# A change to a kernel

A Trainium2 kernel in raw Bass. Each change is traced through the code before it is run; then its result is given, and at the end why.

## The inputs

From the reference program:

~~~python
kernel_name = 'mk_conv_preact_d2_conv_nchw128_3c73a5'
~~~

The reference program's inputs, by name, type and shape:

~~~text
x: float32 [8, 128, 256, 256]
L0_conv_theta_s: float32 [128, 2]
L0_conv_w_dw: float32 [128]
L0_conv_w_pw: float32 [128, 128]
L1_conv_w_c1: float32 [128, 512]
L1_conv_b_c1: float32 [128]
L1_conv_bn1_g: float32 [128]
L1_conv_bn1_b: float32 [128]
L1_conv_dw_w: float32 [128, 1, 3, 3]
L1_conv_dw_b: float32 [128]
L1_conv_gn_g: float32 [128]
L1_conv_gn_b: float32 [128]
L1_conv_pw1_w: float32 [128, 128]
L1_conv_pw1_b: float32 [128]
L1_conv_pw2_w: float32 [128, 128]
L1_conv_pw2_b: float32 [128]
L1_conv_w_c2: float32 [512, 128]
L1_conv_b_c2: float32 [512]
L1_conv_bn2_g: float32 [512]
L1_conv_bn2_b: float32 [512]
~~~

## The kernel

This version passes the check below. Parts that the changes do not touch are left out, as marked.

~~~python
from contextlib import ExitStack
import concourse.bass as bass
from concourse import mybir
F32 = mybir.dt.float32
BF16 = mybir.dt.bfloat16
ALU = mybir.AluOpType
ACT = mybir.ActivationFunctionType
P = 128
B, H, W = 8, 256, 256
HH, HW = H // 2, W // 2
G = 4
BANK = 512
ROWS = 8
CH = ROWS * W
NCH = H // ROWS
SLOTS = 4
NG = NCH // SLOTS
HC = CH // 4
TROWS = 8
# ... lines 20 to 31 stand in the diff
LEAD = 8
assert HC == BANK and NCH % SLOTS == 0 and TILE == 2 * BANK
def preact_kernel(nc, x, theta_s, w_dw, w_pwT, w_c1T, b_c1, bn1_g, bn1_b, dw_w, dw_b, gn_g, gn_b,
                  pw1_wT, pw1_b, pw2_wT, pw2_b, w_c2T, b_c2, bn2_g, bn2_b, out):
    y1_dram = nc.dram_tensor("y1_dram", (B * NT, P, TILE), F32, kind="Internal").ap()
    h2_dram = nc.dram_tensor("h2_dram", (B * NT, P, TILE), F32, kind="Internal").ap()
    with ExitStack() as ctx:
        def sb(name, shape, dt=F32):
            return ctx.enter_context(nc.sbuf_tensor(name, shape, dt))
        def sem(name):
            return ctx.enter_context(nc.semaphore(name))
        ident = sb("ident", [P, P])
        group_mean = sb("group_mean", [P, P])
        all_mean = sb("all_mean", [P, P])
# ... lines 46 to 58 stand in the diff
        bpw1 = sb("bpw1", [P, 1])
        pw2T = sb("pw2T", [P, P])
        bpw2 = sb("bpw2", [P, 1])
# ... lines 62 to 70 left out
        mom = small[:, 0:2]
        gmom = small[:, 2:4]
        gmom_x = small[:, 38:40]
        var, std, rstd, tmp = (small[:, k:k + 1] for k in range(4, 8))
        scale0, scale0r, q0, bias0 = (small[:, k:k + 1] for k in range(8, 12))
        pad_u = small[:, 12:13]
        q1, bias1, h_scale, h_bias = (small[:, k:k + 1] for k in range(13, 17))
        ln_scale, ln_shift, bias_pw1, h2_mean = (small[:, k:k + 1] for k in range(17, 21))
# ... lines 79 to 105 stand in the diff
        x1_buf = [cut(CH) for _ in range(2)]
        ahead = [cut(CH) for _ in range(SLOTS)]
        x1_in = [cut(CH) for _ in range(SLOTS)]
# ... lines 109 to 130 stand in the diff
            return ring[:, 1 + s * ROWS - above:1 + (s + 1) * ROWS + below, :]
        params_in = sem("params_in")
        passed = sem("passed")
        consts_made = sem("consts_made")
        setup_done = sem("setup_done")
        primed = sem("primed")
        dve_step = sem("dve_step")
        mom_ready, gmom_ready = sem("mom_ready"), sem("gmom_ready")
        var_ready, std_ready = sem("var_ready"), sem("std_ready")
        vec_ready, vec_done = sem("vec_ready"), sem("vec_done")
        shift_ready, c1_ready = sem("shift_ready"), sem("c1_ready")
        bn1_ready, ln_ready, bn2_ready = sem("bn1_ready"), sem("ln_ready"), sem("bn2_ready")
# ... lines 143 to 145 left out
        x1_loaded = [sem(f"x1_loaded{s}") for s in range(SLOTS)]
        bias0_ready = sem("bias0_ready")
        u_up, v_done = sem("u_up"), sem("v_done")
        dw_acc, warmed = sem("dw_acc"), sem("warmed")
        y_added, y_ready = sem("y_added"), sem("y_ready")
        y1_loaded = [sem(f"y1_loaded{k}") for k in range(2)]
        h2_loaded = [sem(f"h2_loaded{k}") for k in range(2)]
        x_counted, x_summed = sem("x_counted"), sem("x_summed")
# ... lines 154 to 176 stand in the diff
                  (bc2[:, :], b_c2), (bn2[:, 0, :], bn2_g), (bn2[:, 1, :], bn2_b)]
        def wait_alone(eng, value, *sems):
            for s_ in sems:
                eng.wait_ge(s_, value)
            eng.sem_inc(passed, 1)
        block = ctx.enter_context(nc.Block())
        @block.sync
        def _(sp):
# ... lines 185 to 189 left out
            def load_ring(b, g, s, first=False, last=False):
                t = b * NCH + g * SLOTS + s
                above, below = int(s == 0 and not first), int(s == SLOTS - 1 and not last)
# ... lines 193 to 238 left out
            with sp.Fori(0, NG) as g:
                for s in range(SLOTS):
                    load_x1(B - 1, g, s)
# ... lines 242 to 267 stand in the diff
                    if s % 2 == 0:
                        sp.wait_ge(c2_done, nth(g * SLOTS + s, SLOTS - 1))
                        sp.dma_start(h2_in[s // 2], h2_dram[g * 2 + s // 2]).then_inc(h2_loaded[s // 2], 16)
# ... lines 271 to 273 left out
            for s in range(SLOTS):
                sp.wait_ge(out_stored[s], 16 * (B * NG))
        @block.gpsimd
        def _(pool):
# ... lines 278 to 285 left out
            pool.affine_select(out=groups, in_=groups, compare_op=ALU.is_ge, fill=0.0, base=0,
                               pattern=[[-G, P // G], [0, G]], channel_multiplier=1).then_inc(consts_made, 1)
# ... lines 288 to 293 stand in the diff
                        pool.wait_ge(y_ready, b * NCH + g * SLOTS + (s + 1))
                        pool.dma_start(out[b, :, bass.ds((g * SLOTS + s) * CH, CH)], y_buf[s],
# ... lines 296 to 302 stand in the diff
                act.sem_inc(counter, LEAD)
            def square_root(n):
                act.wait_ge(var_ready, n)
# ... lines 306 to 318 left out
            def take_x1(b, g, s, half, first):
# ... lines 320 to 327 left out
                total = sums_first[:, half, s:s + 1] if first else sums_x1[:, half, bass.ds(g * SLOTS + s, 1)]
                nc.scalar.activation(x1_buf[k][:, half * (CH // 2):(half + 1) * (CH // 2)], banks(half), ACT.Identity,
                                     bias=bias0, accum_out=total).then_inc(x1_ready, 1)
# ... lines 331 to 410 left out
            with act.Fori(0, NG) as g:
                for s in range(SLOTS):
# ... lines 413 to 492 stand in the diff
            act.wait_ge(bn2_ready, 1)
            def gelu_z(t, k):
                act.wait_ge(c2_done, nth(t))
                act.wait_ge(s_done, nth(t, 2))
                for q in range(4):
                    last = nc.scalar.activation(g_buf[k][:, q, :], ps[:, 4 * k + q, :], ACT.Gelu,
                                                bias=z_bias[:, q:q + 1], scale=z_scale[:, q:q + 1])
# ... lines 500 to 512 left out
            for t in range(B * NCH - 2, B * NCH):
                halve(t, t % SLOTS)
# ... lines 515 to 521 stand in the diff
                mm(ps_small[:, 0:2], weights[:, :], mom, start=True, stop=True).then_inc(gmom_ready, 1)
            def vector_product(n, weights, vec, ps_small=ps_small):
                pe.wait_ge(vec_ready, n)
                mm(ps_small[:, 4:5], weights, vec, start=True, stop=True).then_inc(vec_done, 1)
# ... lines 526 to 550 left out
            def prime(bank):
                return mm(ps[:, bank, :], ident[:, :], c2T[:, :, :], start=True, stop=True)
# ... lines 553 to 592 left out
            channel_means(2 * B, group_mean)
            vector_product(2 * B, c1T[:, 0, :], q1)
            pe.wait_ge(c1_ready, B)
# ... lines 596 to 680 stand in the diff
            mm(ps[:, 1, 0:P], h2_mean_row[:, 0, :], h2_mean_row[:, 1, :], start=True, stop=True).then_inc(cov_done, 1)
            pe.wait_ge(cov_ready, 3)
            mm(ps[:, 2, :], gram[:, 0:P], c2T[:, :, :], start=True, stop=True)
# ... lines 684 to 691 left out
            with pe.Fori(0, B * NG) as g:
                for s in range(SLOTS):
# ... lines 694 to 697 left out
                    for q in range(4):
                        last = mm(ps[:, 4 * k + q, :], c2T[:, q, :], h2_in[s // 2][:, k * HC:(k + 1) * HC],
                                  start=True, stop=True)
                    last.then_inc(c2_done, 1)
# ... lines 702 to 708 stand in the diff
                steps[0], steps[1] = base, 0
            def done(ins):
                steps[1] += 1
                ins.then_inc(dve_step, 1)
                dve.wait_ge(dve_step, steps[0] + steps[1])
            def refine(r, s, v):
                done(nc.vector.reciprocal(r, s))
                done(tt(s, r, r, ALU.mult))
# ... lines 717 to 729 stand in the diff
                refine(rstd, std, var)
            dve.wait_ge(params_in, 16 * len(PARAMS))
            dve.wait_ge(consts_made, CONSTS)
            start_steps(0)
            for axis, center, inverse, before, after in ((0, center_y, inv_center_y, up, down),
# ... lines 735 to 743 left out
                done(ts(after, tmp, 0.0, None, ALU.max))
                done(tt(after, after, inverse, ALU.mult))
# ... lines 746 to 762 stand in the diff
            assert steps[1] == SETUP_STEPS
            def count_x(b, g, s, pieces=range(DVE_PIECES)):
# ... lines 765 to 792 left out
            def group_variance(n, gm, ps_means):
                dve.wait_ge(gmom_ready, n)
                done(nc.vector.tensor_copy(gm, ps_means[:, 0:2]))
                done(stt(out=tmp, in0=gm[:, 0:1], scalar=gm[:, 0:1], in1=gm[:, 1:2],
                         op0=ALU.mult, op1=ALU.subtract))
                done(ts(tmp, tmp, 0.0, -1.0, ALU.min, ALU.mult))
                ts(var, tmp, EPS, None, ALU.add).then_inc(var_ready, 1)
            def group_root(n):
                dve.wait_ge(std_ready, n)
                refine(rstd, std, var)
# ... lines 803 to 931 left out
            dve.wait_ge(y1_counted, nth(B * NCH, 1))
# ... lines 933 to 935 left out
            done(tt(h_scale, bn1[:, 0:1], rstd, ALU.mult))
            done(tt(tmp, mom[:, 0:1], h_scale, ALU.mult))
# ... lines 938 to 1017 stand in the diff
                         op0=ALU.mult, op1=ALU.subtract))
# ... lines 1019 to 1040 stand in the diff
            nc.vector.tensor_copy(h2_mean_row[:, 1, :], ps[0:1, 0, 0:P]).then_inc(cov_ready, 1)
            dve.wait_ge(cov_done, 2)
            stt(out=gram[:, 0:P], in0=gram[:, 0:P], scalar=1.0 / count, in1=ps[:, 1, 0:P],
                op0=ALU.mult, op1=ALU.add).then_inc(cov_ready, 1)
# ... lines 1045 to 1049 left out
            ts(z_tmp, ps[:, 4, 0:4], 0.0, EPS, ALU.max, ALU.add).then_inc(var_ready, 1)
            dve.wait_ge(std_ready, 3 * B + 2)
            refine(z_scale, z_std[:, :], z_tmp)
# ... lines 1053 to 1060 stand in the diff
                k = s % 2
                even, odd = (g_buf[k][:, q::2, :].rearrange("p q (r c) -> p q r c", c=HW) for q in range(2))
                dve.wait_ge(g_ready, nth(t))
                tt(s_buf[k][:, :, :, 0, :], even, odd, ALU.add)
                tt(s_buf[k][:, :, :, 1, :], even, odd, ALU.subtract).then_inc(s_done, 1)
                dve.wait_ge(s_done, nth(t))
# ... lines 1067 to 1118 left out
~~~

## The check

Each version is built for the chip and then run in the instruction-level simulator with its race detector on. The run must end, and the outputs must be finite and agree with the reference within bounds. A version can fail by a data race, a semaphore race, a deadlock, NaN or inf, wrong values, a read of memory that it has not written, or a refusal by the build. The simulator fills memory that was never written with NaN and refuses most reads of bytes that still belong to an earlier tile.

## Change 1, to the kernel above

~~~diff
--- before.py
+++ after.py
@@ -20,12 +20,12 @@
 TILE = TROWS * HW
 NT = HH // TROWS
 ACT_TAP = (1, 1)
-PE_TAPS = [(0, 0), (0, 1)]
-DVE_TAPS = [(0, 2), (1, 0), (1, 2), (2, 0), (2, 1), (2, 2)]
-ADDS = len(DVE_TAPS) - 1
-DW_LAG = 2
-TAP_LAG = 3
-SQ_LAG = 4
+POOL_TAPS = [(1, 0), (1, 2), (0, 0)]
+DVE_TAPS = [(0, 1), (0, 2), (2, 0), (2, 1), (2, 2)]
+EARLY = 3
+TILES = B * NT
+RING = 20
+OLD_LAG = RING - 1
 DVE_PIECES = 3
 EPS = 1e-5
 TINY = 2.0 ** -30
@@ -46,13 +46,9 @@
         ones = sb("ones", [P, W])
         theta = sb("theta", [P, 2])
         wdw = sb("wdw", [P, 1])
-        pwT = sb("pwT", [P, P])
-        c1T = sb("c1T", [P, 4, P])
-        c1H = sb("c1H", [P, 4, P])
         bc1 = sb("bc1", [P, 1])
         bn1 = sb("bn1", [P, 2])
         taps = sb("taps", [P, 9])
-        tap_diag = sb("tap_diag", [P, len(PE_TAPS), P])
         bdw = sb("bdw", [P, 1])
         gn = sb("gn", [P, 2])
         pw1T = sb("pw1T", [P, P])
@@ -79,27 +75,19 @@
         z_mean, z_scale, z_bias = small[:, 21:25], small[:, 25:29], small[:, 29:33]
         pad_x = small[:, 37:38]
         z_tmp, z_std = small[:, 33:37], sb("z_std", [P, 4])
-        h2_mean_row = sb("h2_mean_row", [1, 2, P])
-        w_center = sb("w_center", [P, P])
-        w_right = sb("w_right", [P, P])
-        w_c1b = sb("w_c1b", [P, 4, P])
         w_pw1b = sb("w_pw1b", [P, P])
-        stats_x = sb("stats_x", [P, NCH * DVE_PIECES * 6])
-        sums_x = sb("sums_x", [P, 2, NCH])
         part = sb("part", [P, 2])
-        sums_x1 = sb("sums_x1", [P, 3, NCH])
-        sums_first = sb("sums_first", [P, 3, SLOTS])
-        stats_y1 = sb("stats_y1", [P, B * NCH * 6])
-        sums_o = sb("sums_o", [P, 2, NT * 2])
+        sums_o = sb("sums_o", [P, 2, NT])
         warm = sb("warm", [P, 1])
         gram = sb("gram", [P, P + 1])
-        cov_w = sb("cov_w", [P, 4, P])
-        arena = sb("arena", [P, 41300])
+        arena = sb("arena", [P, 49300])
         at = [0]
         def cut(n):
             at[0] += n
-            assert at[0] <= 41300
+            assert at[0] <= 49300
             return arena[:, at[0] - n:at[0]]
+        def four(block):
+            return block.rearrange("p (q n) -> p q n", q=4)
         ring = cut((SLOTS * ROWS + 2) * W).rearrange("p (r c) -> p r c", c=W)
         u_buf = [cut(ROWS * (W + 2)).rearrange("p (r c) -> p r c", c=W + 2) for _ in range(2)]
         v_buf = [cut(CH) for _ in range(2)]
@@ -109,22 +97,62 @@
         squares = cut(CH // 2).bitcast(BF16)
         x_copy, x_squares = (cut(BANK // 2).bitcast(BF16) for _ in range(2))
         y1_out = [cut(TILE) for _ in range(2)]
+        pwT, w_center, w_right = (cut(P) for _ in range(3))
+        c1T, c1H, w_c1b, bands = (four(cut(4 * P)) for _ in range(4))
+        stats_x = cut(NCH * DVE_PIECES * 6)
+        sums_x = cut(2 * NCH).rearrange("p (a n) -> p a n", a=2)
+        sums_x1 = cut(3 * NCH).rearrange("p (a n) -> p a n", a=3)
+        sums_first = cut(3 * SLOTS).rearrange("p (a n) -> p a n", a=3)
+        stats_y1 = cut(B * NCH * 6)
         at[0] = 0
-        h_pad = cut((HH + 2) * (HW + 2)).rearrange("p (r c) -> p r c", c=HW + 2)
-        o_all = cut(HH * HW).rearrange("p (r c) -> p r c", c=HW)
-        y1_in = o_in = [cut(TILE) for _ in range(2)]
-        a_buf = [cut(BANK) for _ in range(2)]
-        h2_buf = [cut(BANK) for _ in range(2)]
+        h_rows = cut((RING * TROWS + 2) * (HW + 2)).rearrange("p (r c) -> p r c", c=HW + 2)
+        o_ring = [cut(TILE) for _ in range(RING)]
+        y1_in = [cut(TILE) for _ in range(2)]
+        a_buf = cut(TILE)
         hT_buf = [cut(4 * (P + 1)).rearrange("p (k c) -> p k c", k=4) for _ in range(2)]
-        o_squares = cut(BANK // 2).bitcast(BF16)
+        o_squares = cut(TILE // 2).bitcast(BF16)
+        pool_a, pool_b, pool_sum = (cut(TILE) for _ in range(3))
         at[0] = 0
         h2_in = [cut(TILE) for _ in range(2)]
         g_buf = [cut(4 * HC).rearrange("p (q n) -> p q n", q=4) for _ in range(2)]
         s_buf = [cut(4 * HC).rearrange("p (n r a c) -> p n r a c", n=2, a=2, c=HW) for _ in range(2)]
         y_buf = [cut(CH) for _ in range(SLOTS)]
+        cov_w = four(cut(4 * P))
+        h2_mean_row = cut(2 * P)[0:1, :].rearrange("p (a n) -> p a n", a=2)
         ps = ctx.enter_context(nc.psum_tensor("ps", [P, 8, BANK], F32))
         ps_small = ps[:, 7, :]
         ps_small_x = ps[:, 7, 8:16]
+        ps_small_o = ps[:, 3, 400:408]
+        z_bank = ps[:, 0:2, :]
+        ps_gram = [ps[:, 3, 160 * r:160 * r + P + 1] for r in range(2)]
+        def dw(t):
+            return ps[:, 4 + 2 * (t % 2):6 + 2 * (t % 2), :].rearrange("p a (r c) -> p (a r) c", c=HW)
+        def flat(block):
+            return block.rearrange("p r c -> p (r c)")
+        def rows(block):
+            return block.rearrange("p (r c) -> p r c", c=HW)
+        def top(t, dy=1):
+            return 1 if dy == 0 and t % NT == 0 else 0
+        def end(t, dy=1):
+            return TROWS - 1 if dy == 2 and t % NT == NT - 1 else TROWS
+        def h_tile(t, dy=1, dx=1):
+            r = 1 + t % RING * TROWS + dy - 1
+            return h_rows[:, r + top(t, dy):r + end(t, dy), dx:dx + HW]
+        def tap_weight(dy, dx):
+            return taps[:, 3 * dy + dx:3 * dy + dx + 1]
+        def tap_order(s):
+            late = [(s - 2, i) for i in range(EARLY, len(DVE_TAPS) + 1)]
+            early = [(s - 1, i) for i in range(EARLY)]
+            return [(t, i) for pair in zip(late, early) for t, i in pair if 0 <= t < TILES]
+        TAP_COUNT = {}
+        for s_ in range(TILES + 2):
+            for t_, i_ in tap_order(s_):
+                TAP_COUNT[t_, i_] = len(TAP_COUNT) + 1
+        def o_made(t):
+            return TAP_COUNT[t, len(DVE_TAPS)]
+        def norm_step(s):
+            return (s - NT - 2) // NT if s >= NT + 2 and (s - 2) % NT == 0 and s < TILES + NT else None
+        POOL_OPS = 2 * len(POOL_TAPS) - 1
         def banks(half):
             return ps[:, 2 * half:2 * half + 2, :].rearrange("p a n -> p (a n)")
         def slot(s, above=0, below=0):
@@ -154,23 +182,22 @@
         x_in_psum, u_done = sem("x_in_psum"), sem("u_done")
         conv_done, x1_ready, sq_done = sem("conv_done"), sem("x1_ready"), sem("sq_done")
         c1_done, y1_ready, y1_counted = sem("c1_done"), sem("y1_ready"), sem("y1_counted")
-        h_ready, dw_put, dw_done, dw_taken, o_squared = sem("h_ready"), sem("dw_put"), sem("dw_done"), sem("dw_taken"), sem("o_squared")
+        h_ready, dw_put, o_squared = sem("h_ready"), sem("dw_put"), sem("o_squared")
+        pool_step, w_ready = sem("pool_step"), sem("w_ready")
         pw1_done, a_ready, pw2_done, h2_ready = sem("pw1_done"), sem("a_ready"), sem("pw2_done"), sem("h2_ready")
         hT_done, hT_ready = sem("hT_done"), sem("hT_ready")
         gram_done, gram_added = sem("gram_done"), sem("gram_added")
         c2_done, g_ready, s_done = sem("c2_done"), sem("g_ready"), sem("s_done")
         x1_stored = [sem(f"x1_stored{k}") for k in range(2)]
         y1_stored = [sem(f"y1_stored{k}") for k in range(2)]
-        h2_stored = [sem(f"h2_stored{k}") for k in range(2)]
+        h2_stored = [sem(f"h2_stored{k}") for k in range(4)]
         out_stored = [sem(f"out_stored{s}") for s in range(SLOTS)]
         def nth(t, back=0):
             return t + (1 + LEAD - back)
         def final(b):
             return isinstance(b, int) and b == B - 1
         CONSTS = 7
-        def adds(b, j):
-            return b * (NT * 2 * ADDS) + j * (2 * ADDS)
-        PARAMS = [(theta[:, :], theta_s), (wdw[:, :], w_dw), (pwT[:, :], w_pwT), (c1T[:, :, :], w_c1T),
+        PARAMS = [(theta[:, :], theta_s), (wdw[:, :], w_dw), (pwT, w_pwT), (c1T[:, :, :], w_c1T),
                   (bc1[:, :], b_c1), (bn1[:, 0:1], bn1_g), (bn1[:, 1:2], bn1_b), (taps[:, :], dw_w),
                   (bdw[:, :], dw_b), (gn[:, 0:1], gn_g), (gn[:, 1:2], gn_b), (pw1T[:, :], pw1_wT),
                   (bpw1[:, :], pw1_b), (pw2T[:, :], pw2_wT), (bpw2[:, :], pw2_b), (c2T[:, :, :], w_c2T),
@@ -242,26 +269,19 @@
             for k in range(2):
                 sp.wait_ge(y1_stored[k], 16 * (B * NT // 2) + 16)
             sp.wait_ge(bn1_ready, 1)
-            def planes_step(b, i, new, old):
-                for k in range(2):
-                    j = i * 2 + k
-                    if new:
-                        sp.wait_ge(h_ready, nth(b * NT + j, 2))
-                        sp.dma_start(y1_in[k], y1_dram[b * NT + j]).then_inc(y1_loaded[k], 16)
-                    if old:
-                        for half in range(2):
-                            sp.wait_ge(h2_ready, nth((b - 1) * (2 * NT) + j * 2 + half))
-                            sp.dma_start(h2_dram[(b - 1) * NT + j, :, half * BANK:(half + 1) * BANK], h2_buf[half]
-                                         ).then_inc(h2_stored[half], 16)
-            def planes(b, new=True, old=True):
-                with sp.Fori(0, NT // 2) as i:
-                    planes_step(b, i, new, old)
-            planes(0, old=False)
-            with sp.Fori(1, B) as b:
-                planes(b)
-            planes(B, new=False)
-            for k in range(2):
-                sp.wait_ge(h2_stored[k], 16 * (B * NT) + 16)
+            for s in range(TILES + OLD_LAG):
+                q = s - OLD_LAG
+                if s < TILES:
+                    if s >= 2:
+                        sp.wait_ge(h_ready, nth(s - 2))
+                    sp.dma_start(y1_in[s % 2], y1_dram[s]).then_inc(y1_loaded[s % 2], 16)
+                if q >= 0:
+                    sp.wait_ge(h2_ready, nth(q))
+                    if q >= 4:
+                        sp.wait_ge(h2_stored[q % 4], 16 * (q // 4))
+                    sp.dma_start(h2_dram[q], o_ring[q % RING]).then_inc(h2_stored[q % 4], 16)
+            for k in range(4):
+                sp.wait_ge(h2_stored[k], 4 * TILES)
             sp.wait_ge(bn2_ready, 1)
             def load_output_group(g):
                 for s in range(SLOTS):
@@ -288,6 +308,29 @@
             pool.wait_ge(consts_made, 6)
             pool.affine_select(out=groups, in_=groups, compare_op=ALU.is_ge, fill=0.0, base=G - 1,
                                pattern=[[G, P // G], [0, G]], channel_multiplier=-1).then_inc(consts_made, 1)
+            def pool_tap(out, t, tap):
+                dy, dx = tap
+                pool.tensor_scalar(rows(out)[:, top(t, dy):end(t, dy), :], h_tile(t, dy, dx), tap_weight(dy, dx), 0.0,
+                                   ALU.mult, ALU.add).then_inc(pool_step, 1)
+            for t in range(TILES):
+                n = t * POOL_OPS
+                pool.wait_ge(h_ready, nth(t))
+                if t:
+                    pool.wait_ge(pool_step, n - 2)
+                pool_tap(pool_b, t, POOL_TAPS[1])
+                if t:
+                    pool.wait_ge(pool_step, n)
+                pool_tap(pool_a, t, POOL_TAPS[0])
+                if t:
+                    pool.wait_ge(dw_acc, o_made(t - 1))
+                pool.wait_ge(pool_step, n + 2)
+                pool.tensor_tensor(pool_sum, pool_a, pool_b, ALU.add).then_inc(pool_step, 1)
+                pool.wait_ge(pool_step, n + 3)
+                pool_tap(pool_a, t, POOL_TAPS[2])
+                pool.wait_ge(pool_step, n + 4)
+                first, last = top(t, POOL_TAPS[2][0]) * HW, end(t, POOL_TAPS[2][0]) * HW
+                pool.tensor_tensor(pool_sum[:, first:last], pool_sum[:, first:last], pool_a[:, first:last],
+                                   ALU.add).then_inc(pool_step, 1)
             with pool.Fori(0, B) as b:
                 with pool.Fori(0, NG) as g:
                     for s in range(SLOTS):
@@ -296,7 +339,7 @@
                                        accum_op=ALU.add).then_inc(out_stored[s], 16)
         @block.scalar
         def _(act):
-            for stored in x1_stored + y1_stored + h2_stored:
+            for stored in x1_stored + y1_stored:
                 act.sem_inc(stored, 16)
             for counter in (x_summed, x_in_psum, x1_ready, sq_done, y1_ready, h_ready, dw_put,
                             a_ready, hT_ready, o_squared, g_ready):
@@ -413,80 +456,71 @@
                     make_y1(B - 1, g, s)
             square_root(2 * B + 1)
             act.wait_ge(bn1_ready, 1)
-            def square_o(b, j):
-                for half in range(2):
-                    act.wait_ge(dw_acc, adds(b, j) + ((ADDS - 1) * 2 + half + 1))
-                    act.wait_ge(o_squared, nth(b * (2 * NT) + j * 2 + half, 1))
-                    nc.scalar.activation(o_squares, o_all[:, bass.ds(j * TROWS + 4 * half, 4), :]
-                                         .rearrange("p r c -> p (r c)"), ACT.Square,
-                                         accum_out=sums_o[:, 1, bass.ds(j * 2 + half, 1)]).then_inc(o_squared, 1)
-            def make_h(b, j, k, count, old):
-                if old:
-                    act.wait_ge(h2_ready, nth((b - 1) * (2 * NT) + j * 2 + 1))
-                act.wait_ge(y1_loaded[k], count * 16 + b * (8 * NT))
-                nc.scalar.activation(h_pad[:, bass.ds(j * TROWS + 1, TROWS), 1:HW + 1],
-                                     y1_in[k].rearrange("p (r c) -> p r c", c=HW), ACT.Gelu,
-                                     bias=h_bias, scale=h_scale).then_inc(h_ready, 1)
-            def copy_hT(b, j):
-                for half in range(2):
-                    act.wait_ge(hT_done, nth(b * (2 * NT) + j * 2 + half))
-                    act.wait_ge(gram_done, nth(b * NT + j, 1))
-                    nc.scalar.activation(hT_buf[half][:, :, 0:P],
-                                         ps[:, 4 + half, :].rearrange("p (k c) -> p k c", k=4),
-                                         ACT.Copy).then_inc(hT_ready, 1)
-            def put_tap(b, j):
-                dy, dx = ACT_TAP
-                for half in range(2):
-                    act.wait_ge(h_ready, nth(b * NT + j))
-                    wait_alone(act, nth(b * (2 * NT) + j * 2 + half, 2), dw_taken)
-                    nc.scalar.activation(ps[:, 6 + half, :].rearrange("p (r c) -> p r c", c=HW),
-                                         h_pad[:, bass.ds(j * TROWS + (4 * half + dy), 4), dx:dx + HW],
-                                         ACT.Copy, scale=taps[:, 3 * dy + dx:3 * dy + dx + 1]).then_inc(dw_put, 1)
-            def planes_step(b, i, new, old):
-                for k in range(2):
-                    j = i * 2 + k
-                    first = isinstance(j, int) and j == 0
-                    n = (b - 1) * (2 * NT) + j * 2
-                    if new and not first:
-                        make_h(b, j - 1, 1 - k, i + k, old)
-                    if old:
-                        for half in range(2):
-                            act.wait_ge(pw1_done, nth(n + half))
-                            act.wait_ge(pw2_done, nth(n + half, 2))
-                            nc.scalar.activation(a_buf[half], ps[:, half, :], ACT.Gelu,
-                                                 bias=bias_pw1).then_inc(a_ready, 1)
-                    if old and not first:
-                        copy_hT(b - 1, j - 1)
-                    if new and not (isinstance(j, int) and j < SQ_LAG):
-                        square_o(b, j - SQ_LAG)
-                    if new and not first:
-                        put_tap(b, j - 1)
+            def make_h(t):
+                p = t % RING
+                if t >= RING:
+                    act.wait_ge(h2_ready, nth(t - RING))
+                act.wait_ge(y1_loaded[t % 2], 16 * (t // 2) + 16)
+                y1 = rows(y1_in[t % 2])
+                if p == 0 and t % NT:
+                    nc.scalar.activation(h_rows[:, RING * TROWS + 1, 1:HW + 1], y1[:, 0, :], ACT.Gelu,
+                                         bias=h_bias, scale=h_scale)
+                if p == RING - 1 and t % NT != NT - 1:
+                    nc.scalar.activation(h_rows[:, 0, 1:HW + 1], y1[:, TROWS - 1, :], ACT.Gelu,
+                                         bias=h_bias, scale=h_scale)
+                nc.scalar.activation(h_tile(t), y1, ACT.Gelu, bias=h_bias, scale=h_scale).then_inc(h_ready, 1)
+            def make_a(q):
+                act.wait_ge(pw1_done, nth(q))
+                if q % NT == 0:
+                    act.wait_ge(ln_ready, q // NT + 1)
+                if q:
+                    act.wait_ge(pw2_done, nth(q - 1))
+                nc.scalar.activation(a_buf, z_bank.rearrange("p a n -> p (a n)"), ACT.Gelu,
+                                     bias=bias_pw1).then_inc(a_ready, 1)
+            def copy_hT(q, half):
+                n = q * 2 + half
+                act.wait_ge(hT_done, nth(n))
+                if q:
+                    act.wait_ge(gram_done, nth(n - 2))
+                nc.scalar.activation(hT_buf[half][:, :, 0:P], ps[:, 2, :].rearrange("p (k c) -> p k c", k=4),
+                                     ACT.Copy).then_inc(hT_ready, 1)
+            def put_tap(t):
+                act.wait_ge(h_ready, nth(t))
+                if t >= 2:
+                    act.wait_ge(dw_acc, o_made(t - 2))
+                nc.scalar.activation(dw(t), h_tile(t, *ACT_TAP), ACT.Copy,
+                                     scale=tap_weight(*ACT_TAP)).then_inc(dw_put, 1)
+            def square_o(t):
+                m = t % NT
+                act.wait_ge(dw_acc, o_made(t))
+                if m == 0 and t:
+                    act.wait_ge(mom_ready, 2 * B + t // NT)
+                if t:
+                    act.wait_ge(o_squared, nth(t - 1))
+                nc.scalar.activation(o_squares, o_ring[t % RING], ACT.Square,
+                                     accum_out=sums_o[:, 1, m:m + 1]).then_inc(o_squared, 1)
             def warm_gelu(n):
                 act.wait_ge(warmed, n)
                 nc.scalar.activation(warm[:, :], ones[:, 0:1], ACT.Gelu).then_inc(warmed, 1)
-            def planes(b, new=True, old=True):
-                warm_gelu(b)
-                if old:
-                    act.wait_ge(ln_ready, b)
-                if new:
-                    act.wait_ge(primed, b + 2)
-                for i in range(2):
-                    planes_step(b, i, new, old)
-                with act.Fori(2, NT // 2) as i:
-                    planes_step(b, i, new, old)
-                if new:
-                    make_h(b, NT - 1, 1, NT // 2, old)
-                if old:
-                    copy_hT(b - 1, NT - 1)
-                if new:
-                    put_tap(b, NT - 1)
-                    for j in range(NT - SQ_LAG, NT):
-                        square_o(b, j)
+            warm_gelu(0)
+            for s in range(TILES + OLD_LAG + 1):
+                q = s - OLD_LAG
+                if s < TILES:
+                    make_h(s)
+                if 0 <= q < TILES:
+                    make_a(q)
+                if q >= 1:
+                    copy_hT(q - 1, 0)
+                b = norm_step(s)
+                if b is not None:
                     square_root(b + (2 * B + 2))
-            planes(0, old=False)
-            with act.Fori(1, B) as b:
-                planes(b)
-            planes(B, new=False)
+                    warm_gelu(b + 1)
+                if s < TILES:
+                    put_tap(s)
+                if q >= 1:
+                    copy_hT(q - 1, 1)
+                if 0 <= s - 2 < TILES:
+                    square_o(s - 2)
             act.wait_ge(var_ready, 3 * B + 2)
             nc.scalar.activation(z_std[:, :], z_tmp, ACT.Sqrt).then_inc(std_ready, 1)
             warm_gelu(B + 1)
@@ -515,7 +549,7 @@
         @block.tensor
         def _(pe):
             mm = nc.tensor.matmul
-            for counter in (conv_done, c1_done, dw_done, pw1_done, pw2_done, hT_done, gram_done, c2_done):
+            for counter in (conv_done, c1_done, pw1_done, pw2_done, hT_done, gram_done, c2_done):
                 pe.sem_inc(counter, LEAD)
             def channel_means(n, weights, ps_small=ps_small):
                 pe.wait_ge(mom_ready, n)
@@ -596,85 +630,63 @@
             with pe.Fori(0, NG) as g:
                 for s in range(SLOTS):
                     c1(B - 1, g, s)
-            def first_conv(b, j, back):
-                n = b * (2 * NT) + j * 2
-                pe.wait_ge(gram_added, nth(b * NT + j, back))
+            def first_conv(q):
+                if q % NT == 0:
+                    pe.wait_ge(w_ready, q // NT + 1)
+                if q:
+                    pe.wait_ge(h2_ready, nth(q - 1))
                 for half in range(2):
-                    pe.wait_ge(a_ready, nth(n + half, 2))
-                    mm(ps[:, half, :], w_pw1b[:, :], o_all[:, bass.ds(j * TROWS + 4 * half, 4), :],
-                       start=True, stop=True).then_inc(pw1_done, 1)
-            def second_conv(b, j):
-                n = b * (2 * NT) + j * 2
+                    last = mm(z_bank[:, half, :], w_pw1b[:, :], o_ring[q % RING][:, half * BANK:(half + 1) * BANK],
+                              start=True, stop=True)
+                last.then_inc(pw1_done, 1)
+            def second_conv(q):
+                pe.wait_ge(a_ready, nth(q))
                 for half in range(2):
-                    pe.wait_ge(a_ready, nth(n + half))
-                    pe.wait_ge(h2_ready, nth(n + half, 2))
-                    mm(ps[:, 2 + half, :], pw2T[:, :], a_buf[half], start=True, stop=True).then_inc(pw2_done, 1)
-            def turn_h2(b, j):
-                n = b * (2 * NT) + j * 2
-                for half in range(2):
-                    pe.wait_ge(h2_ready, nth(n + half))
-                    pe.wait_ge(hT_ready, nth(n + half, 2))
-                    for c in range(4):
-                        last = nc.tensor.transpose(ps[:, 4 + half, c * P:(c + 1) * P],
-                                                   h2_buf[half][:, c * P:(c + 1) * P], ident[:, :])
-                    last.then_inc(hT_done, 1)
-            def gram_tile(b, j):
-                n = b * (2 * NT) + j * 2
-                pe.wait_ge(gram_added, nth(b * NT + j, 1))
-                for half in range(2):
-                    pe.wait_ge(hT_ready, nth(n + half))
-                    for c in range(4):
-                        last = mm(ps[:, 0, 0:P + 1], hT_buf[half][:, c, 0:P], hT_buf[half][:, c, :],
-                                  start=(half == 0 and c == 0), stop=(half == 1 and c == 3))
+                    last = mm(z_bank[:, half, :], pw2T[:, :], a_buf[:, half * BANK:(half + 1) * BANK],
+                              start=True, stop=True)
+                last.then_inc(pw2_done, 1)
+            def turn_h2(q, half):
+                n = q * 2 + half
+                pe.wait_ge(h2_ready, nth(q))
+                if n:
+                    pe.wait_ge(hT_ready, nth(n - 1))
+                for c in range(4):
+                    at_ = half * BANK + c * P
+                    last = nc.tensor.transpose(ps[:, 2, c * P:(c + 1) * P],
+                                               o_ring[q % RING][:, at_:at_ + P], ident[:, :])
+                last.then_inc(hT_done, 1)
+            def gram_half(q, half):
+                b, m = q // NT, q % NT
+                pe.wait_ge(hT_ready, nth(q * 2 + half))
+                if m == 0 and half == 0 and b >= 2:
+                    pe.wait_ge(gram_added, b - 1)
+                for c in range(4):
+                    last = mm(ps_gram[b % 2], hT_buf[half][:, c, 0:P], hT_buf[half][:, c, :],
+                              start=(m == 0 and half == 0 and c == 0),
+                              stop=(m == NT - 1 and half == 1 and c == 3), skip_group_check=True)
                 last.then_inc(gram_done, 1)
-            def dw_half(b, j, half, last_tile=False):
-                below = any(dy == 2 for dy, _ in PE_TAPS) and not last_tile
-                pe.wait_ge(h_ready, nth(b * NT + j, -int(below)))
-                pe.wait_ge(dw_put, nth(b * (2 * NT) + j * 2 + half))
-                for n, (dy, dx) in enumerate(PE_TAPS):
-                    last = mm(ps[:, 6 + half, :], tap_diag[:, n, :],
-                              h_pad[:, bass.ds(j * TROWS + (4 * half + dy), 4), dx:dx + HW],
-                              start=False, stop=(n == len(PE_TAPS) - 1), skip_group_check=True)
-                last.then_inc(dw_done, 1)
-            def planes_step(b, j, new, old):
-                early = isinstance(j, int)
-                before = old and not (early and j == 0)
-                if old:
-                    first_conv(b - 1, j, back=1 if early and j == 0 else 2)
-                if before:
-                    turn_h2(b - 1, j - 1)
-                if new and not early:
-                    dw_half(b, j - DW_LAG, 0)
-                if before:
-                    gram_tile(b - 1, j - 1)
-                if new and not early:
-                    dw_half(b, j - DW_LAG, 1)
-                if old:
-                    second_conv(b - 1, j)
-            def planes(b, new=True, old=True):
-                if old:
-                    pe.wait_ge(ln_ready, b)
-                if new:
-                    prime(7).then_inc(primed, 1)
-                for j in range(DW_LAG):
-                    planes_step(b, j, new, old)
-                with pe.Fori(DW_LAG // 2, NT // 2) as i:
-                    for k in range(2):
-                        planes_step(b, i * 2 + k, new, old)
-                if old:
-                    turn_h2(b - 1, NT - 1)
-                    gram_tile(b - 1, NT - 1)
-                if new:
-                    for j in range(NT - DW_LAG, NT):
-                        for half in range(2):
-                            dw_half(b, j, half, last_tile=(j == NT - 1))
-                    channel_means(b + (2 * B + 1), all_mean)
-                    vector_product(b + (2 * B + 1), pw1T[:, :], ln_shift)
+            def norm_product(n, weights, vec, counter, out, made):
+                pe.wait_ge(counter, n)
+                mm(out, weights[:, :], vec, start=False, stop=True, skip_group_check=True).then_inc(made, 1)
             pe.wait_ge(bn1_ready, 1)
-            planes(0, old=False)
-            with pe.Fori(1, B) as b:
-                planes(b)
-            planes(B, new=False)
+            for s in range(TILES + OLD_LAG + 2):
+                q = s - OLD_LAG
+                if 0 <= q < TILES:
+                    if q % NT == 0:
+                        norm_product(q // NT + (2 * B + 1), pw1T, ln_shift, vec_ready, ps_small_o[:, 4:5], vec_done)
+                    first_conv(q)
+                if 1 <= q <= TILES:
+                    turn_h2(q - 1, 0)
+                b = norm_step(s)
+                if b is not None:
+                    norm_product(b + (2 * B + 1), all_mean, mom, mom_ready, ps_small_o[:, 0:2], gmom_ready)
+                if q >= 2:
+                    gram_half(q - 2, 1)
+                if 0 <= q < TILES:
+                    second_conv(q)
+                if 1 <= q <= TILES:
+                    turn_h2(q - 1, 1)
+                    gram_half(q - 1, 0)
             pe.wait_ge(cov_ready, 1)
             mm(ps[0:1, 0, 0:P], h2_mean, ident[:, :], start=True, stop=True).then_inc(cov_done, 1)
             pe.wait_ge(cov_ready, 2)
@@ -702,7 +714,7 @@
         @block.vector
         def _(dve):
             stt, ts, tt = nc.vector.scalar_tensor_tensor, nc.vector.tensor_scalar, nc.vector.tensor_tensor
-            for counter in (x_counted, u_done, y1_counted, dw_taken, h2_ready, gram_added, s_done):
+            for counter in (x_counted, u_done, y1_counted, h2_ready, s_done):
                 dve.sem_inc(counter, LEAD)
             steps = [0, 0]
             def start_steps(base):
@@ -717,13 +729,6 @@
                 done(tt(s, s, v, ALU.mult))
                 done(ts(s, s, -0.5, 1.5, ALU.mult, ALU.add))
                 done(tt(r, r, s, ALU.mult))
-            def normaliser(n, nth_root):
-                dve.wait_ge(gmom_ready, n)
-                done(nc.vector.tensor_copy(gmom, ps_small[:, 0:2]))
-                done(stt(out=tmp, in0=gmom[:, 0:1], scalar=gmom[:, 0:1], in1=gmom[:, 1:2],
-                         op0=ALU.mult, op1=ALU.subtract))
-                done(ts(tmp, tmp, 0.0, -1.0, ALU.min, ALU.mult))
-                root(nth_root)
             def root(n):
                 ts(var, tmp, EPS, None, ALU.add).then_inc(var_ready, 1)
                 dve.wait_ge(std_ready, n)
@@ -746,17 +751,15 @@
             done(tt(center_w, center_y, center_x, ALU.mult))
             done(tt(center_w, center_w, wdw[:, :], ALU.mult))
             ll, lh, hl, hh = (c1T[:, q, :] for q in range(4))
-            tt(cov_w[:, 0, :], ll, lh, ALU.add)
-            tt(cov_w[:, 1, :], ll, lh, ALU.subtract)
-            tt(cov_w[:, 2, :], hl, hh, ALU.add)
-            done(tt(cov_w[:, 3, :], hl, hh, ALU.subtract))
-            tt(c1H[:, 0, :], cov_w[:, 0, :], cov_w[:, 2, :], ALU.add)
-            tt(c1H[:, 1, :], cov_w[:, 0, :], cov_w[:, 2, :], ALU.subtract)
-            tt(c1H[:, 2, :], cov_w[:, 1, :], cov_w[:, 3, :], ALU.add)
-            done(tt(c1H[:, 3, :], cov_w[:, 1, :], cov_w[:, 3, :], ALU.subtract))
+            tt(bands[:, 0, :], ll, lh, ALU.add)
+            tt(bands[:, 1, :], ll, lh, ALU.subtract)
+            tt(bands[:, 2, :], hl, hh, ALU.add)
+            done(tt(bands[:, 3, :], hl, hh, ALU.subtract))
+            tt(c1H[:, 0, :], bands[:, 0, :], bands[:, 2, :], ALU.add)
+            tt(c1H[:, 1, :], bands[:, 0, :], bands[:, 2, :], ALU.subtract)
+            tt(c1H[:, 2, :], bands[:, 1, :], bands[:, 3, :], ALU.add)
+            done(tt(c1H[:, 3, :], bands[:, 1, :], bands[:, 3, :], ALU.subtract))
             done(ts(c1H[:, :, :], c1H[:, :, :], 0.5, None, ALU.mult))
-            for n, (dy, dx) in enumerate(PE_TAPS):
-                ts(tap_diag[:, n, :], ident[:, :], taps[:, 3 * dy + dx:3 * dy + dx + 1], None, ALU.mult)
             nc.vector.memset(gram[:, :], 0.0).then_inc(setup_done, 1)
             dve.wait_ge(setup_done, 1)
             SETUP_STEPS = 23
@@ -938,80 +941,46 @@
             tt(h_bias, bn1[:, 1:2], tmp, ALU.subtract)
             for k in range(2):
                 dve.wait_ge(y1_stored[k], 16 * (B * NT // 2) + 16)
-            for edge in (0, HH + 1):
-                nc.vector.memset(h_pad[:, edge, :], 0.0)
             for edge in (0, HW + 1):
-                nc.vector.memset(h_pad[:, 1:HH + 1, edge], 0.0)
+                nc.vector.memset(h_rows[:, :, edge], 0.0)
             for k in range(2):
                 last = nc.vector.memset(hT_buf[k][:, :, P], 1.0)
             last.then_inc(bn1_ready, 1)
             dve.wait_ge(bn1_ready, 1)
             MIDDLE = steps[0] + steps[1]
-            def make_h2(b, j):
-                for half in range(2):
-                    n = b * (2 * NT) + j * 2 + half
-                    dve.wait_ge(pw2_done, nth(n))
-                    dve.wait_ge(h2_stored[half], b * (16 * NT) + j * 16 + 16)
-                    dve.wait_ge(hT_done, nth(n, 2))
-                    stt(out=h2_buf[half].rearrange("p (r c) -> p r c", c=HW),
-                        in0=ps[:, 2 + half, :].rearrange("p (r c) -> p r c", c=HW), scalar=bpw2[:, :],
-                        in1=h_pad[:, bass.ds(j * TROWS + (4 * half + 1), 4), 1:HW + 1],
-                        op0=ALU.add, op1=ALU.add).then_inc(h2_ready, 1)
-            def tap(i, j, half):
+            def make_h2(q):
+                dve.wait_ge(pw2_done, nth(q))
+                stt(out=rows(o_ring[q % RING]), in0=z_bank.rearrange("p a (r c) -> p (a r) c", c=HW),
+                    scalar=bpw2[:, :], in1=h_tile(q), op0=ALU.add, op1=ALU.add).then_inc(h2_ready, 1)
+            def add_tap(t, i):
                 dy, dx = DVE_TAPS[i]
-                return (o_all[:, bass.ds(j * TROWS + 4 * half, 4), :],
-                        h_pad[:, bass.ds(j * TROWS + (4 * half + dy), 4), dx:dx + HW],
-                        taps[:, 3 * dy + dx:3 * dy + dx + 1])
-            def take_taps(b, j, last_tile=False):
-                dve.wait_ge(h_ready, nth(b * NT + j, 0 if last_tile else -1))
-                for half in range(2):
-                    o, h, w = tap(0, j, half)
-                    dve.wait_ge(dw_done, nth(b * (2 * NT) + j * 2 + half))
-                    stt(out=o, in0=h, scalar=w, in1=ps[:, 6 + half, :].rearrange("p (r c) -> p r c", c=HW),
-                        op0=ALU.mult, op1=ALU.add).then_inc(dw_taken, 1)
-            def add_taps(b, j, first, end):
-                for i in range(first, end):
-                    for half in range(2):
-                        o, h, w = tap(i, j, half)
-                        if i == 1:
-                            dve.wait_ge(dw_taken, nth(b * (2 * NT) + j * 2 + half))
-                        else:
-                            dve.wait_ge(dw_acc, adds(b, j) + (2 * (i - 2) + half + 1))
-                        total = sums_o[:, 0, bass.ds(j * 2 + half, 1)] if i == ADDS else None
-                        stt(out=o, in0=h, scalar=w, in1=o, op0=ALU.mult, op1=ALU.add,
-                            accum_out=total).then_inc(dw_acc, 1)
-            def add_gram(b, j):
-                dve.wait_ge(gram_done, nth(b * NT + j))
-                dve.wait_ge(gram_added, nth(b * NT + j, 1))
-                tt(gram[:, :], gram[:, :], ps[:, 0, 0:P + 1], ALU.add).then_inc(gram_added, 1)
-            def planes_step(b, j, new, old):
-                early = isinstance(j, int)
-                if new and not (early and j < TAP_LAG):
-                    add_taps(b, j - TAP_LAG, 1, ADDS + 1)
-                if old and not (early and j == 0):
-                    add_gram(b - 1, j - 1)
-                if new and not (early and j < DW_LAG):
-                    take_taps(b, j - DW_LAG)
-                if old:
-                    make_h2(b - 1, j)
-            PLANE_STEPS = 15
-            def planes(b, new=True, old=True):
-                for j in range(TAP_LAG + 1):
-                    planes_step(b, j, new, old)
-                with dve.Fori((TAP_LAG + 1) // 2, NT // 2) as i:
-                    for k in range(2):
-                        planes_step(b, i * 2 + k, new, old)
-                if old:
-                    add_gram(b - 1, NT - 1)
-                if not new:
-                    return
-                for j in range(NT - TAP_LAG, NT):
-                    if j >= NT - DW_LAG:
-                        take_taps(b, j, last_tile=(j == NT - 1))
-                    add_taps(b, j, 1, ADDS + 1)
-                start_steps(b * PLANE_STEPS + MIDDLE)
-                dve.wait_ge(dw_acc, adds(b, NT))
-                dve.wait_ge(o_squared, nth(b * (2 * NT), 1 - 2 * NT))
+                if i == 0:
+                    dve.wait_ge(dw_put, nth(t))
+                else:
+                    dve.wait_ge(dw_acc, TAP_COUNT[t, i - 1])
+                if dy == 2 and t % NT != NT - 1:
+                    dve.wait_ge(h_ready, nth(t + 1))
+                acc = dw(t)[:, top(t, dy):end(t, dy), :]
+                stt(out=acc, in0=h_tile(t, dy, dx), scalar=tap_weight(dy, dx), in1=acc,
+                    op0=ALU.mult, op1=ALU.add).then_inc(dw_acc, 1)
+            def finish_o(t):
+                dve.wait_ge(dw_acc, TAP_COUNT[t, len(DVE_TAPS) - 1])
+                dve.wait_ge(pool_step, (t + 1) * POOL_OPS)
+                if t >= RING:
+                    q = t - RING
+                    dve.wait_ge(h2_stored[q % 4], 16 * (q // 4) + 16)
+                    dve.wait_ge(hT_done, nth(q * 2 + 1))
+                stt(out=o_ring[t % RING], in0=flat(dw(t)), scalar=1.0, in1=pool_sum, op0=ALU.mult, op1=ALU.add,
+                    accum_out=sums_o[:, 0, t % NT:t % NT + 1]).then_inc(dw_acc, 1)
+            def add_gram(b):
+                dve.wait_ge(gram_done, nth((b + 1) * (2 * NT) - 1))
+                if b:
+                    dve.wait_ge(gram_added, b)
+                tt(gram[:, :], gram[:, :], ps_gram[b % 2], ALU.add).then_inc(gram_added, 1)
+            def o_moments(b):
+                nc.vector.memset(ps_small_o, 0.0)
+                dve.wait_ge(dw_acc, o_made((b + 1) * NT - 1))
+                dve.wait_ge(o_squared, nth((b + 1) * NT - 1))
                 done(nc.vector.tensor_reduce(mom, sums_o[:, :, :], mybir.AxisListType.X, ALU.add))
                 done(ts(mom, mom, 1.0 / (HH * HW), None, ALU.mult))
                 done(stt(out=tmp, in0=mom[:, 0:1], scalar=mom[:, 0:1], in1=mom[:, 1:2],
@@ -1019,22 +988,47 @@
                 done(tt(mom[:, 0:1], mom[:, 0:1], bdw[:, :], ALU.add))
                 stt(out=mom[:, 1:2], in0=mom[:, 0:1], scalar=mom[:, 0:1], in1=tmp,
                     op0=ALU.mult, op1=ALU.subtract).then_inc(mom_ready, 1)
-                normaliser(b + (2 * B + 1), b + (2 * B + 2))
+            def o_weights(b):
+                group_root(b + (2 * B + 2))
                 done(tt(ln_scale, rstd, gn[:, 0:1], ALU.mult))
+                dve.wait_ge(pw1_done, nth(b * NT - 1))
+                ts(w_pw1b[:, :], pw1T[:, :], ln_scale, None, ALU.mult).then_inc(w_ready, 1)
                 done(stt(out=ln_shift, in0=bdw[:, :], scalar=gmom[:, 0:1], in1=ln_scale,
                          op0=ALU.subtract, op1=ALU.mult))
                 tt(ln_shift, ln_shift, gn[:, 1:2], ALU.add).then_inc(vec_ready, 1)
-                done(ts(w_pw1b[:, :], pw1T[:, :], ln_scale, None, ALU.mult))
+            def o_bias(b):
                 dve.wait_ge(vec_done, b + (2 * B + 1))
-                tt(bias_pw1, ps_small[:, 4:5], bpw1[:, :], ALU.add).then_inc(ln_ready, 1)
-            planes(0, old=False)
-            with dve.Fori(1, B) as b:
-                planes(b)
-            planes(B, new=False)
-            assert steps[1] == PLANE_STEPS
-            start_steps(MIDDLE + B * PLANE_STEPS)
+                dve.wait_ge(a_ready, nth(b * NT - 1))
+                tt(bias_pw1, ps_small_o[:, 4:5], bpw1[:, :], ALU.add).then_inc(ln_ready, 1)
+            start_steps(MIDDLE)
+            for s in range(TILES + OLD_LAG + 2):
+                q = s - OLD_LAG
+                b = norm_step(s)
+                after = norm_step(s - 1)
+                if b is not None:
+                    o_moments(b)
+                for n, (t, i) in enumerate(tap_order(s)):
+                    if i == len(DVE_TAPS):
+                        finish_o(t)
+                    else:
+                        add_tap(t, i)
+                    if n == 0 and after is not None:
+                        o_bias(after)
+                    if n == 1 and b is not None:
+                        group_variance(b + (2 * B + 1), gmom, ps_small_o)
+                if s >= TILES + 2:
+                    if after is not None:
+                        o_bias(after)
+                    if b is not None:
+                        group_variance(b + (2 * B + 1), gmom, ps_small_o)
+                if 0 <= q < TILES:
+                    make_h2(q)
+                if b is not None:
+                    o_weights(b)
+                if q >= NT + 1 and (q - 1) % NT == 0:
+                    add_gram((q - 1) // NT - 1)
             count = float(B * HH * HW)
-            dve.wait_ge(gram_added, nth(B * NT, 1))
+            dve.wait_ge(gram_added, B)
             ts(h2_mean, gram[:, P:P + 1], 1.0 / count, None, ALU.mult).then_inc(cov_ready, 1)
             dve.wait_ge(cov_done, 1)
             ts(h2_mean_row[:, 0, :], ps[0:1, 0, 0:P], -1.0, None, ALU.mult)
@@ -1053,8 +1047,8 @@
             done(tt(z_scale, z_scale, bn2[:, 0, :], ALU.mult))
             done(tt(z_bias, bc2[:, :], z_mean, ALU.subtract))
             done(tt(z_bias, z_bias, z_scale, ALU.mult))
-            for k in range(2):
-                dve.wait_ge(h2_stored[k], 16 * (B * NT) + 16)
+            for k in range(4):
+                dve.wait_ge(h2_stored[k], 4 * TILES)
             tt(z_bias, z_bias, bn2[:, 1, :], ALU.add).then_inc(bn2_ready, 1)
             def join_bands(g, s):
                 t = g * SLOTS + s
~~~

### Trace

1. Hunks in order.
- Constants: taps split over ACT, Pool (3) and DVE (5); `RING = 20`, `OLD_LAG = 19`, `TILES = 128`.
- Buffers: `pwT`, `c1T`, `c1H` and the stats move into `arena` (49300 floats); new `bands`, `h_rows`, `o_ring`, `pool_a/b/sum`; `cov_w` and `h2_mean_row` move to the third phase.
- PSUM: `z_bank` banks 0-1, transposes bank 2, `ps_gram` and `ps_small_o` bank 3, `dw` banks 4-7.
- Semaphores: `pool_step`, `w_ready`, four `h2_stored`; `dw_done`, `dw_taken` go.
- SP, ACT, PE and DVE middle phases become unrolled loops over s, and Pool gains an unrolled loop over t; `gram_added` and `h2_stored` lose their lead.

2. SBUF space. Phase 2 in floats: 162×130 = 21060, `o_ring` 20480, `y1_in` 2048, `a_buf` 1024, `hT_buf` 1032, `o_squares` 512, pool 3072: 49228, under 49300. Phase 1: ring 8704, u 4128, v 4096, `x1_buf` 4096, `ahead` 8192, `x1_in` 8192, 1024, 512, 2048 = 40992; the added cuts are 384+2048+576+64+96+12+1536 = 4716, total 45708. The arena is 197200 B. Outside it: three 512 B constants, `ones` 1024, `pw1T`, `pw2T`, `w_pw1b` 1536, `c2T` 2048, `gram` 516 and small tiles, about 7.2 KiB. The sum is near 204.5 KB against about 213 KB usable, so it fits. Lines 62 to 70 are left out.

3. Norm schedule. `norm_step(18) = 0`, 34 gives 1, 130 gives 7 (130 < 144). q = 0 falls on s = 19, q = 16 on s = 35. `tap_order(s)` finishes tile s−2, so tile 15 is finished at DVE step 17 and `square_o(15)` runs at ACT step 17. `o_moments(0)` at step 18 comes before `finish_o(16)`, which overwrites `sums_o[:, 0, 0]`; the `done` on the reduce orders them. `square_o(16)` waits `mom_ready >= 17`, the increment of `o_moments(0)`. PE step 18 gives `gmom_ready` 17; ACT `square_root(18)` sits before `put_tap(18)`, which DVE first needs at step 19. `group_variance` follows the n = 1 tap, `add_tap(17, 0)`, needing `dw_put(17)` from ACT step 17. No cycle there. At s = 130, `tap_order` is empty and the `s >= TILES + 2` branch runs `group_variance`; s = 131 runs `o_bias(7)`, but PE issues its `norm_product` for q = 112 at s = 131, after `vec_ready` from DVE step 130. That is met.

4. Ring reuse. `make_h(20)` overwrites slot 0 after `h2_ready >= nth(0)`, made at DVE step 19. The other readers of slot 0 rows are taps of tiles 0 and 1, long finished; ACT has waited `o_made(17)` by then. `finish_o(20)` waits `h2_stored[0] >= 16` and `hT_done >= nth(1)`; `turn_h2(0, 1)` runs at PE step 20, `finish_o(20)` at DVE step 22. SP at s = 19 waits `h2_ready(0)` with loads up to tile 19 issued, so ACT step 19 can run. Row 0 is written at t = 19 for tile 20's dy = 0 taps; row 161 at t = 20 for tile 19's dy = 2 taps, which wait `h_ready(t + 1)`. Those two writes carry no increment, but precede the incrementing activation on the same ACT queue and are read from other engines only after it. At t = 0, `top` skips row 0.

5. PSUM bank 3, accumulation bits. `ps_gram[0]` is columns 0-128, `ps_gram[1]` 160-288, `ps_small_o` 400-407, all in one bank. `gram_half(16, 0)` has `start=True` at PE step 36 (q−1 = 16). `gram_half(15, 1)` is issued at step 36 before it (q−2 = 15), so group 0 has ended when the bits are cleared. The Trainium skill, "PSUM — Partial Sum Buffer", says a start clears bits only, so the data remains for `add_gram(0)`. `norm_product` uses `start=False` onto a zero memset, which is right with bits set or clear. Values hold.

6. PSUM bank 3, concurrent engines. The same skill page says two engines on one bank and quadrant collide even at disjoint columns. The first `gram_half` is at PE step 20, so b = 0 has no gram traffic. For b = 1: `nc.vector.memset(ps_small_o, 0.0)` opens DVE step 34 with no wait before it. DVE's last link to PE is `pw2_done(14)` in `make_h2(14)` at step 33. PE step 33 continues after `second_conv(14)` with `turn_h2(13, 1)` and `gram_half(13, 0)`, which writes bank 3 on all 128 partitions. Nothing on DVE waits `gram_done` there, and PE does not wait on the memset until `mom_ready`. So the memset and those matmuls are unordered in one bank.
- `group_variance(18, ...)` reads `ps_small_o[:, 0:2]` after `gmom_ready`; PE goes straight on to `gram_half(13, 1)` in bank 3, needing only `hT_ready`. Unordered again.
- `add_gram(0)` at DVE step 36 waits `gram_done >= 32`. That semaphore has a PE lead of 8 and `nth(31) = 40`, so the count is right, and group 0 is complete. But PE then writes `ps_gram[1]` through `gram_half(16, 0)` while DVE reads `ps_gram[0]`: the same bank.
These are bank conflicts by the hardware rule; the bytes are disjoint.

7. An earlier candidate at b = 0: the memset of `ps_small_o` has no `then_inc`. PE's `norm_product` is ordered after it only through `mom_ready`, incremented by a later DVE instruction behind several `done` waits. DVE's queue is in order and those waits intervene, so this closes. For b = 1 the memset overwrites columns that `o_bias(0)` read on DVE at step 19, many waits earlier.

8. Pool. n = 5t. Tap into `pool_b` waits `pool_step >= n−2`, the add that read it; `pool_a` waits n; `pool_sum` waits `o_made(t−1)` and n+2. Taps (1,2) and (1,0) have dy = 1, so all rows are written; tap (0,0) for t = 0 writes rows 1-7 and the add uses `first = 128`. Operands are all SBUF. Pool waits only `h_ready(t)`, enough for dy ≤ 1. The padding memset precedes `bn1_ready`, which ACT waits on before `make_h`.

9. `dw` banks. `put_tap(t)` waits `o_made(t−2)`; within a step that has taps of two tiles, the DVE taps alternate between the tiles, in different banks, and each waits the previous tap of its tile, tap 0 `dw_put(t)`. The first `put_tap(1)` writes bank 7, whose phase-1 use ends before `bn1_ready`. Banks 0-1: `first_conv(q)` waits `h2_ready(q−1)`, `second_conv` waits `a_ready(q)`, `make_h2` waits `pw2_done`. Bank 2: `turn_h2` waits `hT_ready(n−1)`; `copy_hT` waits `gram_done(n−2)` before reusing `hT_buf`.

10. Other counts. `h2_stored[k]` ends at 32×16 = 512 = `4 * TILES`, with one store in flight per semaphore. `warmed` reaches 9 after `warm_gelu(0..8)`, matching `warm_gelu(B + 1)`. `o_weights(0)` waits `nth(-1) = 8`, met by the lead. `h2_mean_row` and `cov_w` sit at floats 18432-19200, inside `h_rows`, and are written after `gram_added >= 8`, past all `make_h2` on DVE. Their users in lines 684-691 and 1045-1049 are left out.

11. Weighing. No deadlock, space or value fault turned up. The fault found is bank 3 shared by PE's gram matmuls and DVE's memset, copy and add, with no semaphore between them, first at step 34 and repeated for each later image. It is unordered on every schedule; it is reported only if the detector judges PSUM by bank and not by byte, and with byte-level tracking the version would probably pass. Forecast: a PSUM bank conflict.

Verdict before the run: it fails with a data race (chance of passing: 42 in 100).

### Result

The version failed with a data race.

~~~text
PsumBankConflict: PSUM bank conflict (core 0): DVE WRITE(ps) and the earlier PE WRITE(ps) both use PSUM bank 3, partitions 0-31, and nothing orders them: the earlier instruction is PE instruction #3393 and engine DVE is only synchronized with PE instructions through #3385.
Prior Instruction I-11384 :  PE Matmult out=[dt.float32@ps_set+1536:[[4096, 128], [1, 129]]] in=[dt.float32@arena_set+44999:[[49300, 128], [1, 129]], dt.float32@arena_set+44999:[[49300, 128], [1, 128]]] start_tensor_calc=False stop_tensor_calc=False tile_size=(128, 128) tile_position=(0, 0)  update:S[gram_done]++1
Current Instruction I-17840 : DVE Memset out=[dt.float32@ps_set+1936:[[4096, 128], [1, 8]]] mode=Const constant=0 
~~~

## Trying a fix

Step 6 already found this fault: the DVE Memset at ps_set+1936 is `nc.vector.memset(ps_small_o, 0.0)`, and PE #3393, which updates gram_done, is the last matmul of `gram_half(13, 0)`. DVE knows PE only through #3385. The same step's `group_variance` and `add_gram` overlaps, and `o_bias`, need ordering too.

~~~diff
--- before.py
+++ after.py
@@ -659,6 +659,6 @@
                 b, m = q // NT, q % NT
                 pe.wait_ge(hT_ready, nth(q * 2 + half))
-                if m == 0 and half == 0 and b >= 2:
-                    pe.wait_ge(gram_added, b - 1)
+                if m == 0 and half == 0 and b:
+                    pe.wait_ge(gram_added, b)
                 for c in range(4):
                     last = mm(ps_gram[b % 2], hT_buf[half][:, c, 0:P], hT_buf[half][:, c, :],
@@ -681,4 +681,7 @@
                 if b is not None:
                     norm_product(b + (2 * B + 1), all_mean, mom, mom_ready, ps_small_o[:, 0:2], gmom_ready)
+                    pe.wait_ge(var_ready, b + (2 * B + 2))
+                if 0 <= q < TILES and q % NT == 0:
+                    pe.wait_ge(ln_ready, q // NT + 1)
                 if q >= 2:
                     gram_half(q - 2, 1)
@@ -979,4 +982,6 @@
                 tt(gram[:, :], gram[:, :], ps_gram[b % 2], ALU.add).then_inc(gram_added, 1)
             def o_moments(b):
+                if b:
+                    dve.wait_ge(gram_done, nth(b * (2 * NT) - 6))
                 nc.vector.memset(ps_small_o, 0.0)
                 dve.wait_ge(dw_acc, o_made((b + 1) * NT - 1))
~~~

The memset waits for `gram_half(16b - 3, 0)`, after which PE stops at `mom_ready`. PE then waits for each read: `var_ready`, `ln_ready`, `gram_added`. Each awaited DVE operation needs only PE work issued earlier, so no cycle shows. Counts use the lead of 8 on gram_done and none on the others. A second fault hidden behind step 34, or one in the left-out tail, is the main risk; passing is more likely than not. Chance of passing: 71 in 100.

The patched version passed the check.

The run confirms that ordering bank 3 in both directions clears the check; no hunk was tested alone, and the patched version was not run on a chip. It is a cure: PE holds its gram matmuls while DVE reads, and the two `ps_gram` columns no longer let the next group start during `add_gram`. The waits on `var_ready` at step 18 and `ln_ready` at step 19 precede all gram traffic and are not needed there.

## Why change 1 failed

The deciding rule is stated in the Trainium skill, "PSUM — Partial Sum Buffer": two engines must be ordered per bank and quadrant, even at disjoint columns. Before the change the gram sum had bank 0, guarded by `gram_added` for every tile, and the small products had bank 7; `planes` opened on PE with `pe.wait_ge(ln_ready, b)` when an older image was in flight.

The skill page says that on a chip such an overlap raises `PSUM_COLLISION` and mostly drops the VectorE write; whether the timing overlaps was not run.

The trace in hindsight. Step 6 decided it, naming the memset at s = 34 and `gram_half(13, 0)`. The result settles step 11's doubt: the detector judges PSUM by bank. The further conflicts named at `group_variance` and `add_gram` are ordered in the patched version, through the `var_ready` and `gram_added` waits; the trace missed `o_bias`, now guarded by `ln_ready`.

In step 6, "`add_gram(0)` at DVE step 36 waits `gram_done >= 32`" leaves out the lead of 8: the coded wait is nth(31) = 40, as the step's next sentence gives it.
Steps 2, 9 and 10 rested partly on left-out lines.

To carry over. When a change lets two of TensorE, VectorE and ScalarE access one PSUM bank in the same 32-partition quadrant, check that each access of the one, read or write, is ordered by semaphores against the other's accesses before and after it; disjoint columns do not separate them.
